# A change to a kernel

A Trainium2 kernel in raw Bass. Each change is traced through the code before it is run; then its result is given, and at the end why.

## The inputs

From the reference program:

~~~python
kernel_name = 'mk_gps_d2_gnn_r8_c6ac77'
~~~

The reference program's inputs, by name, type and shape:

~~~text
x: float32 [1250, 1024]
src: int32 [20000]
dst: int32 [20000]
edge_weight: float32 [20000]
L0_gnn_qmask: float32 [50, 60, 2]
L0_gnn_W1: float32 [1024, 512]
L0_gnn_b1: float32 [512]
L0_gnn_gate_w: float32 [4, 1024, 1]
L0_gnn_gate_b: float32 [4, 1]
L0_mix_Wq: float32 [1024, 1024]
L0_mix_bq: float32 [1024]
L0_mix_Wk: float32 [1024, 1024]
L0_mix_bk: float32 [1024]
L0_mix_Wv: float32 [1024, 1024]
L0_mix_bv: float32 [1024]
L0_mix_Wo: float32 [1024, 1024]
L0_mix_bo: float32 [1024]
L0_ffn_gate: float32 [1024, 8]
L0_ffn_experts_w1: float32 [8, 1024, 512]
L0_ffn_experts_w2: float32 [8, 512, 1024]
L0_ffn_experts_w3: float32 [8, 1024, 512]
L1_gnn_bias: float32 [1024]
L1_mix_q_w: float32 [1024, 1024]
L1_mix_q_b: float32 [1024]
L1_mix_k_w: float32 [1024, 1024]
L1_mix_k_b: float32 [1024]
L1_mix_v_w: float32 [1024, 1024]
L1_mix_v_b: float32 [1024]
L1_mix_o_w: float32 [1024, 1024]
L1_mix_o_b: float32 [1024]
L1_ffn_w_gate: int32 [384, 1024]
L1_ffn_w_up: int32 [384, 1024]
L1_ffn_w_down: int32 [1024, 384]
~~~

## The kernel

This version passes the check below. Parts that the changes do not touch are left out, as marked.

~~~python
from contextlib import contextmanager, ExitStack
import math
import numpy as np
import concourse.bass as bass
from concourse import mybir
F32, F32R, I32, U32, U16, BF16 = (mybir.dt.float32, mybir.dt.float32r, mybir.dt.int32, mybir.dt.uint32,
                                  mybir.dt.uint16, mybir.dt.bfloat16)
ALU = mybir.AluOpType
ACT = mybir.ActivationFunctionType
AX = mybir.AxisListType
P = 128
N = 1250
E = 20000
D = 1024
# ... lines 15 to 18 left out
NT = len(CUTS) - 1
TM = N
PITCH = -(-N // P) * P
TC = 10
# ... lines 23 to 25 left out
EP, EK = 125, 160
NBUCK = TC * TC
# ... lines 28 to 38 left out
        self.sem = sem
# ... lines 40 to 45 left out
class Phase:
# ... lines 47 to 58 left out
    def raises(self, n, order, each=1):
        return Signal(self.sem(n), order, each)
# ... lines 61 to 66 left out
    def sb(self, n, shape, d=F32):
        return self.ctx.enter_context(self.nc.sbuf_tensor(f"{self.tag}_{n}", shape, d))
    def banks(self, count):
        return [self.ctx.enter_context(self.nc.psum_tensor(f"{self.tag}_bank{i}", [P, 512], F32))
# ... lines 71 to 84 left out
class Ahead:
# ... lines 86 to 88 left out
    def load(self, e, w_dram, s):
        e.dma_start(self.raw[:, s], w_dram[self.units[s]]).then_inc(self.loaded[s].sem, 16)
class Weights:
    def __init__(self, raw, kept, scale=None):
        self.raw, self.hi, self.lo, self.scale = raw, kept[:, 0], kept[:, 1], scale
# ... lines 94 to 129 left out
def identity(e, t, consts):
    e.memset(t[:], 1.0).then_inc(consts.sem)
    e.wait_ge(*consts["one"])
    e.affine_select(out=t[:], in_=t[:], compare_op=ALU.is_equal, fill=0.0, base=0,
                    pattern=[[1, P]], channel_multiplier=-1).then_inc(consts.sem)
# ... lines 135 to 143 left out
class Norm:
    def __init__(self, p, chunks=range(TC), rows=rows_of, depth=2):
        self.rows, self.depth = rows, depth
# ... lines 147 to 150 left out
    def at(self, t, c):
        return t[0:self.rows(c), c % self.depth:c % self.depth + 1]
    def moments_of(self, e, x, c):
        r, b = self.rows(c), c % self.depth
        for h in range(2):
            e.bn_stats(self.moments[0:r, b, h], x[:, h * (D // 2):(h + 1) * (D // 2)])
        e.drain()
        e.bn_aggr(self.mean[0:r, b], flat(self.moments[0:r, b]))
        e.drain()
        e.tensor_scalar(self.at(self.ve, c), self.mean[0:r, b, 1:2], EPS, None, ALU.add)
        e.drain()
        e.reciprocal(self.at(self.rv, c), self.at(self.ve, c)).then_inc(self.inverse.sem)
# ... lines 163 to 165 left out
    def scale(self, e, out, x, c):
        y, z, ve = (self.at(t, c) for t in (self.y, self.z, self.ve))
        e.wait_ge(*self.rooted[c])
        e.scalar_tensor_tensor(z, y, ve, y, ALU.mult, ALU.mult)
        e.drain()
        e.tensor_scalar(z, z, -0.5, 1.5, ALU.mult, ALU.add)
        e.drain()
        e.tensor_tensor(y, y, z, ALU.mult)
        e.drain()
        return e.tensor_scalar(out, x, self.mean[0:self.rows(c), c % self.depth, 0:1], y, ALU.subtract, ALU.mult)
class Resident:
# ... lines 177 to 195 left out
    def load(self, e, w_dram, u):
        s = u % self.slots
        if u - self.slots >= self.made:
            e.wait_ge(*self.low[u - self.slots])
        e.dma_start(self.raw[:, s], w_dram[u]).then_inc(self.signals[s].sem, 16)
    def make_high(self, e, u):
        s = u % self.slots
        e.wait_ge(*self.loaded[u])
        e.activation(self.hi[u], self.raw[:, s], ACT.Copy).then_inc(self.high.sem)
# ... lines 205 to 214 left out
def sort_and_embed(nc, xh, xl, x_dram, w_dram, bias_dram, x1, res, dram, idx, pay, spill, raw, then, xa, kept, ps, room, place, lent, xb):
    RING, PB, HR, LR, QC, TR, SHIFT = 4, 12, 3, 4, 16, 4, 17
    NB = 102
# ... lines 218 to 222 left out
    assert all(v * OVER >> SHIFT == v // TP for v in range(N)) and EP < P and EK < 256 and EP < 256 and EK % QC == 0
    with Phase(nc, "em") as p:
        sb = p.sb
        C, U = range(TC), range(KC)
# ... lines 227 to 230 left out
        ld, consts = p.raises("ld", ["bias"], 16), p.raises("consts", ["one", "ident"])
        normed, turned, high, low = (p.raises(n_, C) for n_ in ("normed", "turned", "high", "low"))
        done, evicted, summed = (p.raises(n_, C) for n_ in ("done", "evicted", "summed"))
        PIECES, QS = range(NP), range(EK // QC)
# ... lines 235 to 241 stand in the diff
        keys_in = [p.raises(f"keys_in{b}", range(b, len(QS), TR), 16) for b in range(TR)]
        hot_done, picked, piece_summed = (p.raises(n_, PIECES) for n_ in ("hot_done", "picked", "piece_summed"))
        ranked, local = p.raises("ranked", groups), p.raises("local", groups)
        cnt_out = [p.raises(f"cnt_out{b}", range(b, NP, LR), 16) for b in range(LR)]
        cnt_in, offs = (p.raises(n_, [n_], 16) for n_ in ("cnt_in", "offs"))
        fill = p.raises("fill", range(8), 16)
        beyond, spread, based, shown, found, offset = (p.raises(n_, [n_]) for n_ in (
            "beyond", "spread", "based", "shown", "found", "offset"))
        hot_turned, gathered = p.raises("hot_turned", QS), p.raises("gathered", QS)
        first = Ahead(p, raw.rearrange("p s (h n) -> p (s h) n", n=NH), U, "first")
# ... lines 252 to 256 left out
        ident = sb("ident", [P, P])
        src, dst, wgt = sb("src", [EP, EK], I32), sb("dst", [EP, EK], I32), sb("wgt", [EP, EK])
        hs, hd = sb("hs", [EP, EK], I32), sb("hd", [EP, EK], I32)
        fs, fd, fhs, fhd = sb("fs", [EP, EK]), sb("fd", [EP, EK]), sb("fhs", [EP, EK]), sb("fhd", [EP, EK])
        key, keyb = sb("key", [EP, EK]), sb("keyb", [EP, EK], BF16)
        iob, bid, cid = sb("iob", [P, NB, 4], BF16), sb("bid", [P, 1]), sb("cid", [P, 2 * P], BF16)
        tri, ones, eye = sb("tri", [P, P], BF16), sb("ones", [P, P], BF16), sb("eye", [P, P], BF16)
        hot = room.take([EP, HR, PB, EK], BF16)
        own, lent = sb("loc", [EP + 1, LR - 1, PB, EK], BF16), lent[0:EP + 1].bitcast(BF16)
        loc = lambda i: own[:, i % LR] if i % LR < LR - 1 else lent.rearrange("p (b k) -> p b k", b=PB)
        hot_t = lambda q: raw.bitcast(BF16)[0:NBUCK, (q + 2) % TR, 0:QC * EP]
        rank, cnt, incl = room.take([EP, EK], F32), room.take([NBUCK, EK], BF16), sb("incl", [NBUCK, EK])
        bsi, bhi, blo = sb("bsi", [NBUCK, EK], I32), hs[0:NBUCK], hd[0:NBUCK]
        packs = sb("packs", [P, EK * 4], BF16)
        key_t, gm = packs[:, 0:2 * EP].rearrange("p (h n) -> p h n", n=EP), packs[0:NBUCK].rearrange("p (k f) -> p k f", f=4)
        tot, toti, nch, excl, past = (sb("tot", [NBUCK, 1]), sb("toti", [NBUCK, 1], I32), sb("nch", [NBUCK, 1], BF16),
                                      sb("excl", [NBUCK, 1]), sb("past", [NBUCK, 1]))
        ends = sb("ends", [NBUCK, 2 * P], BF16)
# ... lines 275 to 279 left out
        pos, ob, over, posi, lo7, hi7, idf, hif = fs, fd, wgt, src, hs, hd, fhs, fhd
        px = [two_banks(ps, 2 * b).rearrange("p (k n) -> p k n", n=P) for b in range(2)]
        py, pg = [ps[:, 4 + b] for b in range(2)], two_banks(ps, 6)
        got = pg[0:EP, 0:4 * EK].rearrange("p (k f) -> p k f", f=4)
        part = pg[0:EP, 512:512 + 3 * EK]
        pn = pg[:, 1000:1004]
# ... lines 286 to 289 left out
        def _(e):
            def load(c):
                if c >= RING:
                    e.wait_ge(*x_out[c % RING][c - RING])
                e.dma_start(slot(c)[0:rows_of(c)], x_dram[tokens(c)]).then_inc(x_in[c % RING].sem, 16)
            def load_hot(q):
# ... lines 296 to 307 stand in the diff
            load(3)
            e.wait_ge(*key_turned["high"])
            e.dma_start(dram["key_rows"][0:P], key_t[:, 0]).then_inc(keys_out.sem, 16)
            e.dma_start(dram["key_rows"][P:EK], key_t[0:EK - P, 1]).then_inc(keys_out.sem, 16)
            e.wait_ge(*sconsts["ones"])
            for s in range(8):
                e.dma_start(dram["slots"][:, s * NCH // 2:(s + 1) * NCH // 2], empty[:]).then_inc(fill.sem, 16)
            for c in C:
# ... lines 316 to 323 left out
                if c == 8:
                    e.wait_ge(*offset["offset"])
                    e.dma_start(dram["offs"], off[:]).then_inc(offs.sem, 16)
                if c == 8:
                    e.wait_ge(*gathered[6])
                    ahead.load(e, then, 0)
                if c == 9:
                    for s in (1, 2, 3):
                        e.wait_ge(*gathered[6 + s])
                        ahead.load(e, then, s)
# ... lines 334 to 337 left out
                for i in (2 * c, 2 * c + 1):
                    if i < NP:
                        e.wait_ge(*local[last(i)])
                        e.dma_start(dram["cnts"][i * PB:i * PB + wide(i)],
                                    loc(i)[EP:EP + 1, 0:wide(i)]).then_inc(cnt_out[i % LR].sem, 16)
                if c + RING < TC:
                    load(c + RING)
                if c == GROUPS_AT[-1]:
                    for i in range(NP - LR, NP):
                        e.wait_ge(*cnt_out[i % LR][i])
                    e.dma_start(cnt[:], dram["cnts"][0:NBUCK]).then_inc(cnt_in.sem, 16)
# ... lines 349 to 353 left out
        def _(e):
            identity(e, ident, consts)
            e.memset(tri[:], 1.0)
            e.memset(eye[:], 1.0)
            e.memset(ones[:], 1.0)
            e.memset(empty[:], -1.0).then_inc(sconsts.sem)
            e.wait_ge(*sconsts["ones"])
            e.iota(iob[:], [[1, NB], [0, 4]], base=0, channel_multiplier=0, allow_small_or_imprecise_dtypes=True)
            e.iota(bid[:], [[0, 1]], base=0, channel_multiplier=1, allow_small_or_imprecise_dtypes=True)
            e.iota(cid[:], [[1, 2 * P]], base=0, channel_multiplier=0,
                   allow_small_or_imprecise_dtypes=True).then_inc(sconsts.sem)
            e.affine_select(out=eye[:], in_=eye[:], compare_op=ALU.is_equal, fill=0.0, base=0,
                            pattern=[[1, P]], channel_multiplier=-1)
            e.affine_select(out=tri[:], in_=tri[:], compare_op=ALU.is_gt, fill=0.0, base=0,
                            pattern=[[1, P]], channel_multiplier=-1).then_inc(sconsts.sem)
        @block.tensor
        def _(e):
            def turn(c):
                r, b = rows_of(c), c % 2
                e.wait_ge(*normed[c])
                if c >= 2:
                    e.wait_ge(*low[c - 2])
                for k in U:
                    m = e.transpose(px[b][:, k, 0:r], xn[0:r, b, k * P:(k + 1) * P], ident[0:r, 0:r])
                m.then_inc(turned.sem)
            def count(m):
# ... lines 380 to 382 left out
                if m == 0:
                    e.wait_ge(*key_turned["high"])
                else:
                    e.wait_ge(*local[groups[m - 1]])
                e.matmul(pg[0:EP + 1, 0:3 * EK], tri[0:EP, 0:EP + 1], flat(hot[:, i % HR, 3 * j:3 * j + 3]),
                         start=True, stop=True).then_inc(ranked.sem)
            def add(m):
# ... lines 390 to 392 left out
                a = e.matmul(part, eye[0:EP, 0:EP], flat(loc(i)[0:EP, 3 * j:3 * j + 3]),
                             start=m == 0, stop=m == len(groups) - 1)
                if (i, j) == last(i):
                    a.then_inc(piece_summed.sem)
            def gather(q):
                e.wait_ge(*hot_turned[q])
                for k in range(QC):
# ... lines 400 to 413 stand in the diff
                if c >= 2:
                    e.wait_ge(*evicted[c - 2])
                for k in U:
                    if c == 0:
# ... lines 418 to 428 left out
                    if c == 6 and k == 5:
                        e.wait_ge(*beyond["beyond"])
                        e.matmul(pn[0:NBUCK, 0:1], tri[0:NBUCK, 0:NBUCK], nch[:], start=True, stop=True)
                        e.matmul(pn[:, 1:2], ones[0:NBUCK], nch[:], start=True, stop=True).then_inc(spread.sem)
                    if c == 6 and k == KC - 1:
                        e.wait_ge(*based["based"])
# ... lines 435 to 437 left out
                        gather(GATHER_AT[c][k - KC + 4])
                    if c == 7 and k == 0:
                        e.wait_ge(*shown["shown"])
                        for t in range(2):
# ... lines 442 to 448 stand in the diff
        @block.scalar
        def _(e):
            def split(c):
                r = rows_of(c)
                e.wait_ge(*turned[c])
                e.activation(xh[:, :, tokens(c)], px[c % 2][:, :, 0:r], ACT.Copy).then_inc(high.sem)
            def take(m):
                i, j = groups[m]
                e.wait_ge(*ranked[i, j])
                if j == 0 and i >= LR:
                    e.wait_ge(*piece_summed[i - LR])
                    e.wait_ge(*cnt_out[i % LR][i - LR])
# ... lines 461 to 473 stand in the diff
                    take(m)
                if c + 1 < TC:
                    split(c + 1)
                for m in mine[2:4]:
# ... lines 478 to 485 left out
        def _(e):
            d = e.drain
            def moments_of(c):
                e.wait_ge(*x_in[c % RING][c])
                n.moments_of(e, slot(c)[0:rows_of(c)], c)
            def scale(c):
                r = rows_of(c)
                if c >= 2:
                    e.wait_ge(*turned[c - 2])
                n.scale(e, xn[0:r, c % 2], slot(c)[0:r], c).then_inc(normed.sem)
# ... lines 496 to 500 left out
            def make_hot(i):
# ... lines 502 to 505 left out
                e.tensor_tensor(by4(hot[:, i % HR, 0:wide(i)]), by4(keyb[:].unsqueeze(1).broadcast_to([EP, wide(i), EK])),
                                iob[0:EP, b].unsqueeze(2).broadcast_to([EP, wide(i), EK // 4, 4]),
                                ALU.is_equal).then_inc(hot_done.sem)
            def pick(i):
                e.wait_ge(*local[last(i)])
                o = loc(i)[0:EP, 0:wide(i)]
                e.tensor_tensor(o, o, hot[:, i % HR, 0:wide(i)], ALU.mult).then_inc(picked.sem)
# ... lines 513 to 519 stand in the diff
            e.tensor_scalar(hs[:], fs[:], float(OVER), None, ALU.mult)
            e.tensor_scalar(hd[:], fd[:], float(OVER), None, ALU.mult)
            d()
            e.tensor_scalar(hs[:], hs[:], SHIFT, None, ALU.arith_shift_right)
            e.tensor_scalar(hd[:], hd[:], SHIFT, None, ALU.arith_shift_right)
            d()
            e.tensor_copy(fhs[:], hs[:])
# ... lines 527 to 536 stand in the diff
            e.wait_ge(*sconsts["rows"])
            make_hot(0)
            for u in range(2, 5):
                w.make_low(e, u)
            make_hot(1)
            for u in range(5, KC):
                w.make_low(e, u)
            moments_of(2)
            e.wait_ge(*ld["bias"])
            for c in C:
                r, b = rows_of(c), c % 2
                if c + 1 < TC:
                    split(c + 1)
                if c == 0:
# ... lines 551 to 565 stand in the diff
                    e.wait_ge(*cnt_in["cnt_in"])
                    e.tensor_tensor_scan(incl[:], cnt[:], cnt[:], 0.0, ALU.add, ALU.max)
                    d()
                    e.tensor_scalar(tot[:], incl[:, EK - 1:EK], float(HOME * P), 0.0, ALU.subtract, ALU.max)
# ... lines 570 to 577 left out
                    e.tensor_copy(nch[:], toti[:]).then_inc(beyond.sem)
                    e.tensor_copy(gm[:, :, 0], bhi[:])
                    e.tensor_copy(gm[:, :, 1], blo[:])
                if c == 7:
                    e.wait_ge(*found["found"])
                    e.tensor_copy(bk[:], pn[:, 2:4])
# ... lines 584 to 596 left out
                    e.tensor_scalar(bkb[:], sbf[:], float(TC), float(NBUCK - TC), ALU.is_ge, ALU.mult)
                    e.tensor_scalar(far[:], far[:], float(WB), float(WB * WB), ALU.is_ge, ALU.mult)
# ... lines 599 to 609 left out
                if c == 9:
# ... lines 611 to 615 left out
                    e.scalar_tensor_tensor(ob[:], key[:], -float(HOME * P), ob[:], ALU.mult, ALU.add)
                    d()
                    e.tensor_scalar(over[:], rank[:], float(HOME * P), None, ALU.is_ge)
                    e.scalar_tensor_tensor(pos[:], key[:], float(HOME * P), rank[:], ALU.mult, ALU.add)
# ... lines 620 to 635 left out
                    e.wait_ge(*x1_out[b][c - 2])
                if c == TC - 2:
                    e.wait_ge(*x_out[2][6])
                e.tensor_tensor(x1_of(c)[0:r], py[b][0:r], bias[0:r], ALU.add).then_inc(evicted.sem)
# ... lines 640 to 645 stand in the diff
                    pick(i)
                for i in range(2 * c + 3, min(2 * c + 5, NP)):
                    make_hot(i)
                if c == 7:
# ... lines 650 to 655 stand in the diff
        stored = x_out[0:2] + x1_out
        p.hand_on(*ahead.loaded, *stored, begun)
    return ahead, stored, begun
def project(nc, tag, at, xh, xl, w_dram, base, out, raw, first, more, at_stored, base_stored, then, then_scale, xr, kept, ps, ar):
    SLOTS, MADE, BEGUN = 4, 4, 4
    with Phase(nc, tag) as p:
        C, U, HALVES = range(TC), range(KC), [slice(0, D // 2), slice(D // 2, D)]
# ... lines 663 to 666 left out
        consts = p.raises("consts", ["one", "ident"])
# ... lines 668 to 676 left out
        ident = p.sb("ident", [P, P])
        px = [two_banks(ps, 2 * b).rearrange("p (k n) -> p k n", n=P) for b in range(2)]
        py = [two_banks(ps, 4 + 2 * b) for b in range(2)]
        block = p.block()
        @block.sync
        def _(e):
# ... lines 683 to 694 left out
            for c in C:
# ... lines 696 to 698 left out
                if c == 1:
                    e.wait_ge(*w.low[KC - 1])
                    for s in range(2):
                        ahead.load(e, then, s)
# ... lines 703 to 709 left out
        def _(e):
            identity(e, ident, consts)
        @block.tensor
        def _(e):
            def turn(c):
                r, b = rows_of(c), c % 2
                e.wait_ge(*normed[c])
                if c >= 2:
                    e.wait_ge(*low[c - 2])
                for k in U:
                    m = e.transpose(px[b][:, k, 0:r], xn[0:r, k * P:(k + 1) * P], ident[0:r, 0:r])
                m.then_inc(turned.sem)
            e.wait_ge(*consts["ident"])
            for c in C:
# ... lines 724 to 728 left out
                for k in U if c else U[BEGUN:]:
                    if c == 0 and k >= MADE:
                        e.wait_ge(*w.low[k])
                    if c and k == KC - 2:
                        turn(c - 1)
# ... lines 734 to 749 left out
        def _(e):
            def split_at(c):
                e.wait_ge(*at_in[c % 2][c])
                e.activation(xh[:, :, tokens(c)], ar[:, c % 2, :, 0:rows_of(c)], ACT.Copy).then_inc(at_high.sem)
            def split(c):
# ... lines 755 to 757 left out
                e.activation(xh[:, :, tokens(c)], px[c % 2][:, :, 0:r], ACT.Copy).then_inc(high.sem)
# ... lines 759 to 808 left out
def project_and_count(nc, tag, at, w_dram, bias_dram, res, dram, c16, first, more, at_stored, xr, halves, ps, ox, ar0):
    SLOTS, MADE, HB, HOT, PAIR = 4, 4, TC // 2, 3, 2
    UN = HB * HOME
    with Phase(nc, tag) as p:
        C, U, HALVES = range(TC), range(KC), [slice(0, D // 2), slice(D // 2, D)]
# ... lines 814 to 821 left out
        s_in, b_in, consts = p.raises("s_in", ["slots"], 16), p.raises("b_in", ["bias"], 16), p.raises("consts", ["iota"])
        at_high, at_low = (p.raises(n_, C[1:]) for n_ in ("at_high", "at_low"))
        based, done, summed = (p.raises(n_, C) for n_ in ("based", "done", "summed"))
# ... lines 825 to 842 left out
        py = [two_banks(ps, b) for b in (2, 0)]
# ... lines 844 to 846 left out
        turn = {g: n for n, g in enumerate(groups)}
# ... lines 848 to 856 left out
        def _(e):
# ... lines 858 to 865 left out
            e.dma_start(slots[:], dram["slots"].rearrange("p (c f) -> p c f", f=4)[:, 0:NST]).then_inc(s_in.sem, 16)
# ... lines 867 to 869 left out
            e.dma_start(bias[:], bias_dram.broadcast_to([P, D])).then_inc(b_in.sem, 16)
            for c in range(3):
                load_x(c)
            for c in C:
                if c + 2 < TC:
                    load_at(c + 2)
                if c < WB:
                    e.wait_ge(*added[last_weighed((c, 1))])
                    move(e, dram["wmat"][nodes(c)], wacc[:, c % 2], stored[c % 2].sem)
# ... lines 879 to 888 left out
        def _(e):
            e.iota(iot[:], [[1, P]], base=0, channel_multiplier=0,
                   allow_small_or_imprecise_dtypes=True).then_inc(consts.sem)
# ... lines 892 to 940 left out
        def _(e):
            def split_at(c):
# ... lines 943 to 946 left out
                e.activation(xh[c % 2][:, :, 0:r], ar[c % 2][:, :, 0:r], ACT.Copy).then_inc(at_high.sem)
            def make_real(g):
# ... lines 949 to 952 left out
                e.activation(hr[:, n % PAIR], hd[:, turn[g] % HOT, :, 0:TP], ACT.Copy).then_inc(cast.sem)
            def scale(g, from_, to):
                n = kept[g]
                for u in range(from_, to):
                    c = slot(g) + u
                    a = e.activation(ws[:, n % PAIR, u, 0], hs[:, turn[g] % HOT, u, 0:TP], ACT.Copy,
                                     scale=whi[:, c:c + 1].bitcast(F32))
                if to == UN:
                    a.then_inc(scaled.sem)
            def note(sub):
# ... lines 963 to 965 left out
                e.activation(c16[0:TP, h * HB + f:h * HB + f + nb, nodes(i)], pc[nth[sub] % 2][0:TP, 0:nb, 0:TP],
                             ACT.Copy).then_inc(noted.sem)
            w.make_high(e, 4)
            e.wait_ge(*s_in["slots"])
            for t, field in ((s4, 0), (d4, 1)):
                e.activation(t[:], slots[:, :, field].unsqueeze(2).broadcast_to([P, NST, 4]), ACT.Copy).then_inc(fours.sem)
# ... lines 972 to 991 left out
        def _(e):
# ... lines 993 to 1028 left out
            def rebase(c):
                t = xr[0:rows_of(c), c % 3]
                e.wait_ge(*x_in[c % 3][c])
                e.tensor_tensor(t, t, bias[0:rows_of(c)], ALU.add).then_inc(based.sem)
            def evict(c):
                t = xr[0:rows_of(c), c % 3]
                e.wait_ge(*based[c])
# ... lines 1036 to 1043 left out
            e.wait_ge(*consts["iota"])
# ... lines 1045 to 1074 left out
def graph_overflow(nc, dram, c16, spill):
# ... lines 1076 to 1078 left out
    with Phase(nc, "gb") as p:
        sb, ctx = p.sb, p.ctx
        ld, st = p.raises("ld", ["slots", "wmat", "offc", "offw"], 16), p.raises("st", ["wmat"], 16)
        consts, split, counts = p.raises("consts", ["iota", "zero"]), p.raises("split", ["wlo"]), p.raises("c16", ["c16"])
# ... lines 1083 to 1103 left out
        def turn(e, sem, value):
            e.wait_ge(sem, value)
            e.sem_inc(spare, 1)
        @block.sync
        def _(e):
            with some(e):
                e.dma_start(slots[:], dram["slots"].rearrange("p (c f) -> p c f", f=4)[:, NST:]).then_inc(ld.sem, 16)
# ... lines 1111 to 1118 left out
        def _(e):
            with some(e):
                e.iota(iot[:], [[1, P]], base=0, channel_multiplier=0,
                       allow_small_or_imprecise_dtypes=True).then_inc(consts.sem)
                e.memset(cacc[:, NBUCK * TP:], 0.0)
                e.memset(wacc[:, WB * WB * TP:], 0.0).then_inc(consts.sem)
# ... lines 1125 to 1157 left out
        def _(e):
            with some(e):
# ... lines 1160 to 1165 left out
                e.wait_ge(*consts["zero"])
                e.tensor_copy(cacc[:, 0:NBUCK * TP], counted)
                def hot(i, h):
                    for field, out, sem in ((0, hs, source[h]), (1, hd, target[h])):
                        t = slots[:, bass.ds(i * BODY + h * UN, UN), field]
                        e.tensor_tensor(out[:, h], t.unsqueeze(2).broadcast_to([P, UN, P]),
                                        iot[:].unsqueeze(1).broadcast_to([P, UN, P]), ALU.is_equal).then_inc(sem)
# ... lines 1173 to 1189 left out
                e.tensor_copy(counted, cacc[:, 0:NBUCK * TP]).then_inc(counts.sem)
def attention(nc, tag, xh, xl, at, w_dram, bq_dram, bkv_dram, softly, raw, first, then, xr, xr_free, kept, ps, begun, place, onto, beside=None, taken=(), room=None):
# ... lines 1192 to 1195 left out
    with Phase(nc, tag) as p:
        p.take(*first.loaded, *taken, begun)
        J, C, T = range(PAIRS // 2), range(TC), range(NT)
# ... lines 1199 to 1209 left out
        ld, consts = p.raises("ld", ["bq"], 16), p.raises("consts", [("mask", 0), ("mask", 1), "kv"])
# ... lines 1211 to 1258 left out
        def _(e):
            def load(u):
                n = nth[u]
                if n > SLOTS:
                    e.wait_ge(*low[line[n - SLOTS]])
                e.dma_start(raw[:, n % SLOTS], w_dram[u[0] * 3 + u[1]]).then_inc(loaded[n % SLOTS].sem, 16)
            def load_bias(j):
                e.dma_start(bkv[:], bkv_dram[j:j + 1].broadcast_to([P, 2 * W2])).then_inc(bld.sem, 16)
# ... lines 1267 to 1301 left out
        def _(e):
            for a in range(2):
                for b in range(2):
                    i = e.memset(mask[64 * a:64 * a + 64, 64 * b:64 * b + 64], 1.0 if a == b else 0.0)
                i.then_inc(consts.sem)
                e.wait_ge(*consts["mask", a])
            e.memset(mf[:], 0.0)
            e.memset(kv[:, 0, :, :, W2:KW].bitcast(F32), 1.0)
            e.memset(kv[:, 1, :, :, W2:KW].bitcast(F32), 0.0).then_inc(consts.sem)
# ... lines 1311 to 1313 left out
        def _(e):
# ... lines 1315 to 1349 left out
            def gather(j, c):
                r, s = rows_of(c), chunk_nth[j, c] % RING
                if c == 0:
                    e.wait_ge(*consts["kv"])
# ... lines 1354 to 1417 left out
        def _(e):
            def hi(u):
# ... lines 1420 to 1424 left out
                e.activation(held(0, u), raw[:, nth[u] % SLOTS], ACT.Copy).then_inc(high.sem)
# ... lines 1426 to 1436 left out
            def ask_high(q, t):
# ... lines 1438 to 1441 left out
                e.activation(qh[:, tile(t)], qf[:, tile(t)], ACT.Copy).then_inc(q_high.sem)
            def den(q, t):
                if softly:
# ... lines 1445 to 1448 left out
                    e.activation(dn[n % 2][:, 0:width(t)], num_den(q, t)[1], ACT.Copy, bias=1e-6).then_inc(den_raw.sem)
            def key(j, c):
# ... lines 1451 to 1462 left out
                e.activation(kv[0:r, 0, s, :, 0:W2], f, ACT.Copy).then_inc(kv_high.sem)
            def memory(j):
                e.wait_ge(*m_raw[j])
                e.activation(mh[:, :, 0:MW], mf[:, :, 0:MW], ACT.Copy).then_inc(m_high.sem)
# ... lines 1467 to 1470 left out
            def pairs_high():
                e.wait_ge(*pairs_in["pairs"])
                e.wait_ge(*q_done[B, 2])
                e.activation(oh[:, part], ar[:, part], ACT.Copy).then_inc(at_high.sem)
            def one_high(q):
                e.wait_ge(*at_out[q, 0])
                e.activation(oh[:, q], ats[:, 0:P], ACT.Copy).then_inc(at_high.sem)
# ... lines 1478 to 1541 left out
        def _(e):
# ... lines 1543 to 1571 left out
            def key(j, c):
# ... lines 1573 to 1615 left out
            e.wait_ge(*consts["kv"])
# ... lines 1617 to 1679 left out
EX = 8
TOP = 2
NTILE = (TOP * N + EX * (P - 1)) // P
SEATS = (TC + 1) * P
SPARE = NTILE - (TOP * N + P - 1) // P
HID = 512
# ... lines 1686 to 1688 left out
def graph_layer(nc, tag, g, cnt, dram, zero, seats, res, res_stored, rows, xn, gate_dram, gate, logits, given):
    HOPS, HALF, RING, LATE, JOINT = 4, TC // 2, 4, 2, 3
    HWID = (HALF * TP, HALF * TP)
    K, T = range(HOPS), range(TC)
    ABW = -(-HALF * TP // 4) * 2
    with Phase(nc, tag) as p:
# ... lines 1695 to 1697 left out
        ld, consts = p.raises("ld", ["gb", "gate"], 16), p.raises("consts", ["zero", "one", "ident", "clear", "tri"])
# ... lines 1699 to 1725 left out
        ident, ones = given["ident"], p.sb("ones", [P, P])
# ... lines 1727 to 1741 left out
        def _(e):
            for c in T[:HALF]:
                e.dma_start(g[:, c], dram["x1"][c * TP:c * TP + P]).then_inc(x1_first.sem, 16)
                if c == 0:
                    e.dma_start(flat(gw[:]), dram["gate_w"][0:1].broadcast_to([P, 2 * NH])).then_inc(gld.sem, 16)
            e.dma_start(gb[:], dram["gate_b"].broadcast_to([P, HOPS])).then_inc(ld.sem, 16)
            for c in T[HALF:-1]:
                e.dma_start(g[:, c], dram["x1"][c * TP:c * TP + P]).then_inc(x1s.sem, 16)
            move(e, g[:, TC - 1], dram["x1"][nodes(TC - 1)], x1_last.sem)
            e.wait_ge(*blank["zero"])
            for k in K:
                if k:
                    e.wait_ge(*diag_ready[k - 1, 1])
                    e.dma_start(flat(gw[:]), dram["gate_w"][k:k + 1].broadcast_to([P, 2 * NH])).then_inc(gld.sem, 16)
                if k == 1:
# ... lines 1757 to 1759 left out
                    for c in T[:2 * HALF - 2]:
                        move(e, rows[c], res[nodes(c)], x_in[c].sem)
# ... lines 1762 to 1764 left out
            for c in EARLY:
                e.wait_ge(*added[c])
                move(e, res[nodes(c)], rows[c], x_out[c].sem)
                if c == 2:
                    for f, l in ((0, TC - 2), (1, TC - 1)):
                        e.wait_ge(*x_out[f][f])
                        e.wait_ge(*scaled[f])
                        move(e, rows[l], res[nodes(l)], x_in[l].sem)
        @block.gpsimd
        def _(e):
            e.memset(ga[:], 0.0)
            e.memset(gs[:], 0.0).then_inc(consts.sem)
# ... lines 1777 to 1782 left out
            e.memset(xn, 0.0).then_inc(consts.sem)
            e.memset(given["before"][:, 0], 0.0)
            e.memset(given["ones"][:], 1.0)
            e.memset(given["tri"][:], 1.0).then_inc(consts.sem)
            e.wait_ge(*consts["tri"])
# ... lines 1788 to 1794 left out
        def _(e):
            e.wait_ge(*consts["ident"])
# ... lines 1797 to 1807 left out
            def turn(c):
                e.wait_ge(*scaled[c])
                if c:
                    e.wait_ge(*copied[c - 1])
                for u in range(KC):
                    m = e.transpose(bank[2 + u // 4][:, u % 4 * P:u % 4 * P + TP], xn[0:TP, c, u * P:(u + 1) * P],
                                    ident[0:TP, 0:TP])
                m.then_inc(turned.sem)
# ... lines 1816 to 1870 left out
        def _(e):
# ... lines 1872 to 1882 left out
            for k in K:
                for h in range(2):
                    for s in range(TC + 1):
                        if s < TC:
# ... lines 1887 to 1895 left out
                            if h == 0:
                                if (k, s) == (0, 0):
                                    e.wait_ge(*scales["dis"])
                                e.activation(gh[0:r, s], g[0:r, s], ACT.Copy, scale=dis[0:r, s:s + 1]).then_inc(g_high.sem)
                        if s >= 1:
# ... lines 1901 to 1906 left out
                            e.activation(ah[0:r, b, 0:HWID[h]], af[0:r, (c + 2 * h) % 4, 0:HWID[h]],
                                         ACT.Copy).then_inc(a_high.sem)
# ... lines 1909 to 1928 left out
        def _(e):
# ... lines 1930 to 1937 left out
            e.wait_ge(*consts["zero"])
# ... lines 1939 to 1951 left out
            def spread(o):
# ... lines 1953 to 1968 left out
            def moments_of(c):
                t = rows[c][0:TP, NH:D]
                e.wait_ge(*x_in[c][c])
                e.tensor_tensor(t, t, g[0:TP, c], ALU.add).then_inc(added.sem)
                e.drain()
                norm.moments_of(e, rows[c][0:TP], c)
            def scale(c):
                if c == 0:
                    e.wait_ge(*consts["clear"])
                norm.scale(e, xn[0:TP, c], rows[c][0:TP], c).then_inc(scaled.sem)
            shared = [[d for d in range(HALF) if BANKS[h][d] in BANKS[1 - h]] for h in range(2)]
            rest = [[d for d in range(HALF) if d not in shared[h]] for h in range(2)]
            def aside(s, h, o, k, half):
# ... lines 1982 to 2004 left out
                elif s == LATE + 6:
                    spread(o).then_inc(diag_ready.sem)
# ... lines 2007 to 2077 left out
def route(nc, tag, g, res, gate, logits, seats, seat, answer, share, plan, rows, early, x_in, w_dram, exraw, given, blank):
    with Phase(nc, tag) as p:
        C, U, H, M = range(TC), range(KC), TC - len(x_in), logits.shape[1]
# ... lines 2081 to 2098 left out
        io, step, before, tri, ones, ident = (given[n_] for n_ in ("io", "step", "before", "tri", "ones", "ident"))
        first, shift = p.sb("first", [TP, EX]), p.sb("shift", [TP, EX])
# ... lines 2101 to 2103 left out
        past, jump = p.sb("past", [TP, NTILE, EX]), p.sb("jump", [TP, NTILE, EX])
# ... lines 2105 to 2152 left out
        def _(e):
            def turn(c):
                b = c % 2
                if c >= H:
                    e.wait_ge(*normed[c])
                if c >= M + 2:
                    e.wait_ge(*copied[c - 2])
                for k in U:
                    m = e.transpose(px[b][:, k, 0:TP], xn(c)[0:TP, k * P:(k + 1) * P], ident[0:TP, 0:TP])
                m.then_inc(turned.sem)
# ... lines 2163 to 2199 left out
        def _(e):
            d = e.drain
            def moments_of(c):
                e.wait_ge(*x_in[c - H][c])
                t = rows[c][0:TP, NH:D]
                e.tensor_tensor(t, t, g[0:TP, c], ALU.add).then_inc(added.sem)
                d()
                n.moments_of(e, rows[c][0:TP], c)
            def scale(c):
                e.wait_ge(*cleared[c])
                n.scale(e, xn(c)[0:TP], rows[c][0:TP], c).then_inc(normed.sem)
# ... lines 2211 to 2314 left out
def experts(nc, tag, seats, served, w_dram, plan, raw, units_in, xr, xr_free, raw_, then):
    RING = 6
    STEPS = range(NTILE + 1)
    with Phase(nc, tag) as p:
        T = range(NTILE)
        UP, DOWN = range(KC), range(KC, UNITS)
        line = [(i, u) for s in STEPS for i, part in ((s, UP), (s - 1, DOWN)) for u in part if 0 <= i < NTILE]
        turn = {unit: n for n, unit in enumerate(line)}
# ... lines 2323 to 2330 left out
        consts = p.raises("consts", ["one", "ident"])
# ... lines 2332 to 2339 left out
        ident = p.sb("ident", [P, P])
        pg, pu, ph = (p.ctx.enter_context(nc.psum_tensor(f"{tag}_{n}", [P, HID], F32)) for n in ("pg", "pu", "ph"))
        px = p.ctx.enter_context(nc.psum_tensor(f"{tag}_px", [P, KC, P], F32))
        py = p.ctx.enter_context(nc.psum_tensor(f"{tag}_py", [P, 2, HID], F32))
# ... lines 2344 to 2347 left out
        def _(e):
# ... lines 2349 to 2357 left out
            def load(i, u):
                if i:
                    e.wait_ge(*low[i - 1, u])
                e.dma_start(raw[u], w_dram[bass.ds(units[i] + u, 1)].rearrange("a p n -> p (a n)"),
                            **(dict(cond=news[i] > 0) if i or u < FIRST else {})).then_inc(loaded[u].sem, 16)
# ... lines 2363 to 2510 left out
def serve(nc, tag, xh, xl, served, answer, share, w_dram, bias_dram, bias2_dram, res, raw, first, res_stored, then, xr, served_last, kept, ps, place):
    with Phase(nc, tag) as p:
        C, U = range(TC), range(KC)
        HALVES = [slice(0, D // 2), slice(D // 2, D)]
# ... lines 2515 to 2518 left out
        ld, consts = p.raises("ld", ["bias", "bias2"], 16), p.raises("consts", ["one", "ident"])
# ... lines 2520 to 2531 left out
        ident = p.sb("ident", [P, P])
        px = [two_banks(ps, 2 * b).rearrange("p (k n) -> p k n", n=P) for b in range(2)]
        py = [two_banks(ps, 4 + 2 * b) for b in range(2)]
        block = p.block()
        @block.sync
        def _(e):
            def load(c):
                if c >= 3:
                    e.wait_ge(*x_out[c % 3][c - 3])
                move(e, xr[:, c % 3], res[nodes(c)], x_in[c % 3].sem)
# ... lines 2542 to 2576 left out
        def _(e):
            def turn(c):
                r, b = TP, c % 2
                e.wait_ge(*normed[c])
                if c >= 2:
                    e.wait_ge(*low[c - 2])
                for k in U:
                    m = e.transpose(px[b][:, k, 0:r], xn[0:r, b, k * P:(k + 1) * P], ident[0:r, 0:r])
                m.then_inc(turned.sem)
# ... lines 2586 to 2642 left out
            def scale(c):
                r = TP
                if c >= 2:
                    e.wait_ge(*turned[c - 2])
                n.scale(e, xn[0:r, c % 2], xr[0:r, c % 3], c).then_inc(normed.sem)
# ... lines 2648 to 2684 left out
def gated_mlp(nc, tag, xh, xl, up_dram, down_dram, hc, dtype, scale, res, out, raw, first, res_stored, xr, kept, ps, begun):
    units = 2 * hc
    T, C, U = range(NT), range(TC), range(hc)
    HALVES = [slice(0, D // 2), slice(D // 2, D)]
    with Phase(nc, tag) as p:
# ... lines 2690 to 2712 left out
        def _(e):
            def load(c):
                if c >= 3:
                    e.wait_ge(*stored[c % 3][c - 3])
                e.dma_start(xr[0:rows_of(c), c % 3], res[tokens(c)]).then_inc(x_in[c % 3].sem, 16)
# ... lines 2718 to 2818 left out
def build(nc, io):
    SCALE = 1.0 / 127.0
    dram = lambda n, shape, d=F32: nc.dram_tensor("scratch_" + n, shape, d).ap()
# ... lines 2822 to 2831 left out
    with ExitStack() as ctx:
        sb = lambda n, shape, d=F32: nc.sbuf_tensor(n, shape, d)
        spill = ctx.enter_context(sb("spill", [P, 1], I32))
# ... lines 2835 to 2840 left out
        def halves(layer):
            with sb(f"kept{layer}", [P, 2, 4, D], F32R) as kept, \
                    nc.psum_tensor(f"ps{layer}", [P, 8, D // 2], F32) as ps:
# ... lines 2844 to 2848 left out
        with sb("counts", [P, TC, N], U16) as cnt:
# ... lines 2850 to 2864 left out
            with sb("g", [P, TC, NH]) as g, sb("exlast", [P, UNITS - FIRST, D]) as last, \
                    sb("gate", [P, KC, EX]) as gate, sb("logits", [TP, 3, EX]) as logits, \
                    ExitStack() as more:
                rows = [xr[:, 0], xr[:, 1], xr[:, 2], raw[:, 1], raw[:, 2], last[:, 5], last[:, 6], last[:, 7],
# ... lines 2869 to 2898 left out
def kernel(**a):
# ... lines 2900 to 2912 left out
    ins = dict(
        x=g("x"),
        src=g("src").reshape(EP, EK), dst=g("dst").reshape(EP, EK), edge_weight=g("edge_weight").reshape(EP, EK),
# ... lines 2916 to 2931 left out
    io = {n: nc.dram_tensor("in_" + n, v.shape, mybir.dt.from_np(v.dtype), kind="ExternalInput").ap()
          for n, v in ins.items()}
    io["out"] = nc.dram_tensor("out_y", (N, D), F32, kind="ExternalOutput").ap()
# ... lines 2935 to 2938 left out
~~~

## The check

Each version is built for the chip and then run in the instruction-level simulator with its race detector on. The run must end, and the outputs must be finite and agree with the reference within bounds. A version can fail by a data race, a semaphore race, a deadlock, NaN or inf, wrong values, a read of memory that it has not written, or a refusal by the build. The simulator fills memory that was never written with NaN and refuses most reads of bytes that still belong to an earlier tile.

## Change 1, to the kernel above

~~~diff
--- before.py
+++ after.py
@@ -235,7 +235,7 @@
         wide = lambda i: min(PB, NB - i * PB)
         groups = [(i, j) for i in PIECES for j in range(wide(i) // 3)]
         last = lambda i: (i, wide(i) // 3 - 1)
-        e_in, sconsts = p.raises("e_in", ["src", "dst", "wgt"], 16), p.raises("sconsts", ["ones", "rows", "tri"])
+        e_in, w_in, sconsts = p.raises("e_in", ["src", "dst"], 16), p.raises("w_in", ["wgt"], 16), p.raises("sconsts", ["ones", "rows", "tri"])
         keyed, key_turned, keys_in_rows = (p.raises(n_, o) for n_, o in (
             ("keyed", ["key"]), ("key_turned", ["low", "high"]), ("keys_in_rows", ["key"])))
         keys_out = p.raises("keys_out", ["low", "high"], 16)
@@ -296,12 +296,14 @@
                 if q >= TR:
                     e.wait_ge(*gathered[q - TR])
                 e.dma_start(hot_t(q), dram["keys"][q:q + 1].broadcast_to([NBUCK, QC * EP])).then_inc(keys_in[q % TR].sem, 16)
+            load(0)
+            load(1)
             e.dma_start(src[:], dram["src"]).then_inc(e_in.sem, 16)
             e.dma_start(dst[:], dram["dst"]).then_inc(e_in.sem, 16)
-            e.dma_start(wgt[:], dram["edge_weight"]).then_inc(e_in.sem, 16)
-            load(0)
-            load(1)
-            for u in U:
+            for u in U[:2]:
+                first.load(e, w_dram, u)
+            e.dma_start(wgt[:], dram["edge_weight"]).then_inc(w_in.sem, 16)
+            for u in U[2:]:
                 first.load(e, w_dram, u)
             load(2)
             e.dma_start(bias[:], bias_dram.broadcast_to([P, NH])).then_inc(ld.sem, 16)
@@ -400,14 +402,14 @@
                     m = e.matmul(got[:, q * QC + k], hot_t(q)[:, k * EP:(k + 1) * EP], gm[:, q * QC + k],
                                  start=True, stop=True)
                 m.then_inc(gathered.sem)
+            e.wait_ge(*consts["ident"])
+            turn(0)
+            turn(1)
             e.wait_ge(*sconsts["tri"])
             e.wait_ge(*keyed["key"])
             e.matmul(pg[:, 0:EP], keyb[:, 0:P], eye[0:EP, 0:EP], start=True, stop=True)
             e.matmul(pg[0:EK - P, P:P + EP], keyb[:, P:EK], eye[0:EP, 0:EP], start=True,
                      stop=True).then_inc(keys_in_rows.sem)
-            e.wait_ge(*consts["ident"])
-            turn(0)
-            turn(1)
             for c in C:
                 r, b = rows_of(c), c % 2
                 e.wait_ge(*low[c])
@@ -442,7 +444,9 @@
                             f = e.matmul(pn[:, 2 + t:3 + t], ends[:, t * P:(t + 1) * P], ones[0:NBUCK, 0:1],
                                          start=True, stop=True)
                         f.then_inc(found.sem)
-                if c + 2 < TC:
+                    if c == 7 and k == 2:
+                        turn(c + 1)
+                if c + 2 < TC and c != 6:
                     turn(c + 2)
             e.wait_ge(*q_low["q"])
             query.begin(e, ps, xh, xl).then_inc(begun.sem)
@@ -461,13 +465,13 @@
                 e.activation(flat(loc(i)[:, 3 * j:3 * j + 3]), pg[0:EP + 1, 0:3 * EK], ACT.Copy).then_inc(local.sem)
             n.root(e, 0)
             n.root(e, 1)
-            e.wait_ge(*keys_in_rows["key"])
-            e.activation(key_t[:, 0], pg[:, 0:EP], ACT.Copy).then_inc(key_turned.sem)
-            e.activation(key_t[0:EK - P, 1], pg[0:EK - P, P:P + EP], ACT.Copy).then_inc(key_turned.sem)
             for u in U:
                 w.make_high(e, u)
                 if u == 1:
                     split(0)
+                    e.wait_ge(*keys_in_rows["key"])
+                    e.activation(key_t[:, 0], pg[:, 0:EP], ACT.Copy).then_inc(key_turned.sem)
+                    e.activation(key_t[0:EK - P, 1], pg[0:EK - P, P:P + EP], ACT.Copy).then_inc(key_turned.sem)
             for c in C:
                 mine = range(KC * c, min(KC * c + KC, len(groups))) if c in GROUPS_AT else ()
                 for m in mine[:2]:
@@ -513,7 +517,11 @@
             def turn_hot(q):
                 e.wait_ge(*keys_in[q % TR][q])
                 e.tensor_scalar(hot_t(q), hot_t(q), bid[0:NBUCK, 0:1], None, ALU.is_equal).then_inc(hot_turned.sem)
-            e.wait_ge(*e_in["wgt"])
+            moments_of(0)
+            moments_of(1)
+            scale(0)
+            scale(1)
+            e.wait_ge(*e_in["dst"])
             e.tensor_copy(fs[:], src[:])
             e.tensor_copy(fd[:], dst[:])
             d()
@@ -527,10 +535,6 @@
             e.tensor_copy(fhd[:], hd[:])
             d()
             e.scalar_tensor_tensor(keyb[:], fhd[:], float(TC), fhs[:], ALU.mult, ALU.add).then_inc(keyed.sem)
-            moments_of(0)
-            moments_of(1)
-            scale(0)
-            scale(1)
             w.make_low(e, 0)
             w.make_low(e, 1)
             split(0)
@@ -551,15 +555,6 @@
                     make_hot(2)
                 if c + 2 < TC:
                     scale(c + 2)
-                if c == 6:
-                    e.wait_ge(*spread["spread"])
-                    e.tensor_copy(excl[:], pn[0:NBUCK, 0:1])
-                    e.tensor_copy(spill[:], pn[:, 1:2])
-                    d()
-                    e.tensor_copy(gm[:, :, 2:4], excl[:].unsqueeze(2).broadcast_to([NBUCK, EK, 2])).then_inc(based.sem)
-                    e.tensor_tensor(past[:], excl[:], nch[:], ALU.add)
-                    d()
-                    e.tensor_scalar(ends[:], cid[0:NBUCK], past[:, 0:1], None, ALU.is_ge).then_inc(shown.sem)
                 if c == 5:
                     e.wait_ge(*piece_summed[NP - 1])
                     e.tensor_reduce(rank[:], part.rearrange("p (b k) -> p k b", b=3), AX.X, ALU.add)
@@ -640,6 +635,15 @@
                 e.drain()
                 t = slot(c)[0:r, 0:NH]
                 e.tensor_tensor(t, t, x1_of(c)[0:r], ALU.add).then_inc(summed.sem)
+                if c == 5:
+                    e.wait_ge(*spread["spread"])
+                    e.tensor_copy(excl[:], pn[0:NBUCK, 0:1])
+                    e.tensor_copy(spill[:], pn[:, 1:2])
+                    d()
+                    e.tensor_copy(gm[:, :, 2:4], excl[:].unsqueeze(2).broadcast_to([NBUCK, EK, 2])).then_inc(based.sem)
+                    e.tensor_tensor(past[:], excl[:], nch[:], ALU.add)
+                    d()
+                    e.tensor_scalar(ends[:], cid[0:NBUCK], past[:, 0:1], None, ALU.is_ge).then_inc(shown.sem)
                 if c + 3 < TC:
                     moments_of(c + 3)
                 for i in range(2 * c, min(2 * c + 2, NP)):
@@ -650,6 +654,7 @@
                     e.scalar_tensor_tensor(key[:], fhd[:], float(TC), fhs[:], ALU.mult, ALU.add)
                     e.scalar_tensor_tensor(pay[:, :, 0], fhs[:], -float(TP), fs[:], ALU.mult, ALU.add)
                     e.scalar_tensor_tensor(pay[:, :, 1], fhd[:], -float(TP), fd[:], ALU.mult, ALU.add)
+                    e.wait_ge(*w_in["wgt"])
                     e.tensor_copy(pay[:, :, 2], wgt[:])
                     e.memset(pay[:, :, 3], 0.0)
         assert [c % RING for c in (TC - 2, TC - 1)] == [0, 1] and 6 % RING == 2
~~~

### Trace

1. Hunks in order, all in `sort_and_embed`.
 - Semaphores: `e_in` shrinks to src and dst (final value 32). `w_in` is new (one wait, value 16).
 - Sync queue: `load(0)` and `load(1)` go first, then src, dst, weight units 0 and 1, wgt on `w_in`, and units 2 and up.
 - Tensor start: `turn(0)` and `turn(1)` (px, banks 0 to 3) move ahead of the two key matmuls into pg (bank 6).
 - Tensor loop: the transposes of chunk 8 move from the end of c=6 to c=7, k=2.
 - Scalar start: the two `key_t` copies move behind `make_high(0)`, `make_high(1)` and `split(0)`.
 - Vector start: moments and scale of chunks 0 and 1 come before the key arithmetic, which now waits on `e_in["dst"]`.
 - Vector loop: the spread/based/shown block moves from c=6, after `scale(8)`, to c=5, after `summed`.
 - Pay block: a `w_in["wgt"]` wait is added before `pay[:, :, 2]` is written.

2. Input semaphores. src and dst each add 16, so the dst wait is 32, the sum of both. The Trainium skill's DMA page warns that an intermediate value on a semaphore shared by DMAs in flight proves nothing about one of them; 32 is the whole total, so both have landed. `fs` and `fd` read only src and dst. Among printed lines wgt is read by `e.tensor_copy(pay[:, :, 2], wgt[:])`, now behind the `w_in` wait for 16. Can `over`, which is wgt, be written before that DMA lands? `over` is written under `if c == 9`. The pay copy sits under `if c == 7` on the same Vector queue, and its `w_in` wait comes first. The DMA is therefore finished before the overwrite, and the new signal has one increment and one meaning.

3. Sync queue. Chunks 0 and 1 take the branch without a wait, since `c >= RING` is false for RING=4. `first.load` has no wait either. Nothing on this queue blocks before `key_turned["high"]`, which follows `load(3)`. The increments on each `x_in` and `loaded` semaphore keep their order.

4. Does the new start form a cycle?
 - Vector: `moments_of(0)` needs `x_in[0]`, and `scale(0)` needs `rooted[0]`.
 - Scalar: begins the shown sequence with `n.root(e, 0)` and `n.root(e, 1)`, which need Vector's `inverse` from moments 0 and 1. Both moments come before both scales.
 - Tensor: `turn(0)` needs ident and `normed[0]`, and `turn(1)` needs `normed[1]`. Neither needs keys. It then waits for tri and `keyed`.
 - Vector gives `keyed` after `scale(1)` and `e_in`, with no need of Tensor.
 - Scalar: `make_high(0)`, `make_high(1)`, `split(0)` on `turned[0]`, then `keys_in_rows`.
 - Vector: `make_low(0)`, `make_low(1)` and `split(0)` need only the Scalar work before the `keys_in_rows` wait.
 Every edge points backwards, so the start runs through.

5. PSUM at the start. The key matmuls write pg columns 0 to 124 and 128 to 252, all in bank 6. Scalar reads them after `keys_in_rows`, raised by the second matmul. The next writer of bank 6 is `count(0)`, at columns 0 to 479, which waits `key_turned["high"]`, raised by the later of the two copies. `turn(0)` uses banks 0 and 1 and `turn(1)` banks 2 and 3, so no accumulation in bank 6 is touched. `count(0)` sits in c=0 behind `low[0]`. Scalar reaches the key copies without needing c=0, so that wait resolves.

6. Vector start data. `scale` has drains between its dependent steps, and its result is not read by the key arithmetic. fs, fd, hs and hd are their own tensors. The drain after the src and dst copies is unchanged. `keyb` is still produced before `make_hot(0)`, which also waits `sconsts["rows"]`.

7. The moved block at Vector c=5. It waits `spread`, given by Tensor at c=6, k=5. Can Tensor get there while Vector stands at the end of c=5?
 - End of Tensor c=5: `turn(7)` needs `normed[7]`, from `scale(7)` earlier in Vector c=5, and `low[5]`, from Vector c=4.
 - Tensor c=6: `low[6]` comes from `split(6)` at the top of Vector c=5; `evicted[4]` is older.
 - k=5: `beyond`. The removed nine lines end right before `if c == 5:`, and the `cnt_in` wait and the nch copy follow in that branch. `beyond` is thus raised in c=5, before the moved block.
 - Piece work: Vector c=5 has already waited `piece_summed[NP - 1]`, so no counting remains that would need a later `pick` or `make_hot`.
 The left-out Tensor lines around k 0 to 4 cannot be checked here; the printed waits close without Vector c=6.

8. Data of the moved block. `part` (pg columns 512 to 991) shares bank 7 with pn (columns 1000 to 1003). Vector's reduce of `part` precedes `beyond`, hence precedes the spread matmuls. Vector reads pn after `spread`; meanwhile Tensor works on py and then stops at k=7 on `based`. The reads of pn finish at `d()`, before the `based` increment. gm fields 0 and 1 are written earlier in c=5 on the same queue, and the drain covers them before `based`. `past` reads excl after that drain, and `ends` reads past after another. cid was covered by `sconsts["rows"]`. The matmuls from `ends` wait `shown`, so pn is not rewritten while it is read.

9. `turn(8)` at c=7, k=2. The c=6 tail is skipped by `c != 6`; c=7 still ends with `turn(9)`. The increments on `turned` stay in order 0 to 9, each once. Its waits are `normed[8]`, from `scale(8)` in Vector c=6, and `low[6]`, from Vector c=5. `scale(8)` itself needs `turned[6]`, made at the end of Tensor c=4.

10. Who needs `turned[8]`, and can Tensor be stuck before k=2? Scalar c=7 `split(8)` and then Vector c=7 `split(8)` need it. Tensor c=7 needs `low[7]` (Vector c=6), `evicted[5]` (Vector c=5) and, at k=0, `shown` (now Vector c=5). None comes from Vector c=7. The printed gather uses index `k - KC + 4`, with KC = 8 for D = 1024, so a gather falls at k of 4 or more, after the transposes. Any `hot_turned` given by Vector c=7 after its `split(8)` can therefore still arrive. Vector's `found` comes from k=0.

11. PSUM for `turn(8)`. It writes px[0], banks 0 and 1, while py[1] in bank 5 has an accumulation open. The Trainium skill's PSUM page limits what a starting matmul clears to its own bank and quadrants, so the py sums survive. Scalar's and Vector's reads of chunk 6 in px[0] ended with `low[6]`, because the low part needs the high part first.

12. Last trips. Vector c=7 `scale(9)` needs `turned[7]`, and Tensor's `turn(9)` at the end of c=7 needs `normed[9]` and `low[7]`. Tensor c=8 needs `low[8]`, which follows `turned[8]` from k=2. Sync's waits on `gathered` and `offset` see no new edge. One more semaphore is added; the total in use stands in lines left out.

13. No fault follows from the printed lines. The riskiest change is Vector waiting for `spread` at the end of c=5 while Tensor must enter c=6. It closes with `split(c + 1)` and `scale(c + 2)` at the top of Vector c=5, plus `beyond` in the same trip. The remaining doubt is in left-out Tensor and Vector lines. The forecast is a pass.

Verdict before the run: it passes the check (chance of passing: 86 in 100).

### Result

The version failed with a data race.

~~~text
RaceCondition: Single-core race (core 0)
READ(em_keyb) without proper synchronization with prior op WRITE(em_keyb) which is DVE instruction #27, but this READ is only synchronized with DVE instructions through #26.
Prior Instruction I-1085 : DVE TensorScalarPtr out=[dt.bfloat16@em_keyb_set:[[160, 125], [1, 160]]] in=[dt.float32@em_fhd_set:[[160, 125], [1, 160]], 10, dt.float32@em_fhs_set:[[160, 125], [1, 160]]] op0=AluOpType.mult reverse0=False op1=AluOpType.add reverse1=False apply_transpose=False is_tensor_scalar_addr=False is_scalar_tensor_tensor=True is_tensor_tensor_scan=False negate_second_output=False  update:S[em_keyed]++1
Current Instruction I-1093 : DVE TensorTensor wait:S[em_sconsts]>=2 out=[dt.bfloat16@counts_set+6144:[[12500, 125], [1, 1920]]] in=[dt.bfloat16@em_keyb_set:[[160, 125], [0, 12], [1, 160]], dt.bfloat16@em_iob_set:[[408, 125], [4, 12], [0, 40], [1, 4]]] op=AluOpType.is_equal  update:S[em_hot_done]++1
~~~

## Trying a fix

The message names two Vector instructions. The `scalar_tensor_tensor` that writes `em_keyb` and raises `em_keyed` is DVE #27. The `tensor_tensor` of `make_hot(0)` reads `em_keyb`, raises `em_hot_done`, and is ordered only through #26. Its own wait, `em_sconsts` at 2, comes from gpsimd and says nothing of #27. Before the change, `moments_of(0)`, `moments_of(1)`, `scale(0)` and `scale(1)` stood between write and read, and their drains finished the write. The change moved those four calls in front of the key arithmetic. The printed lines between are now `make_low(0)` to `split(0)` and the rows wait, and by the message nothing there completes #27. Step 6 checked queue order only. A repair is a drain after the write and before `make_hot(0)`. Placed before the rows wait, it leaves the `keyed` signal and the early low parts untouched. The other moved block carries its own drains between write and read.

~~~diff
--- before.py
+++ after.py
@@ -539,4 +539,5 @@
             w.make_low(e, 1)
             split(0)
+            d()
             e.wait_ge(*sconsts["rows"])
             make_hot(0)
~~~

The drain completes the write of `keyb` before `make_hot(0)` reads it, and it covers `make_hot(1)` as well. It waits only for Vector work already issued, so it adds no edge between engines and no semaphore count or space. The remaining risk is a fault that this early race hid: the `spread` wait at the end of c=5 or `turn(8)` inside c=7, both beside left-out lines. The printed waits there close, so a pass is likely. Chance of passing: 86 in 100.

The patched version passed the check.

The run confirms that one `d()` before `make_hot(0)` ends the race and that no second fault stood behind it in the check; the patched version was not run on a chip. The patch cures the fault and keeps every moved block. No further place to mend shows in the printed lines.

## Why change 1 failed

The rule that decides the case comes from the message: program order on Vector does not cover a read after a write.

Before the change the pair had the drains of the four moved calls between them. There was likely a second cover: Scalar waited for `keys_in_rows`, which Tensor raises after waiting for `keyed`, before `w.make_high(e, 0)`, on whose result `w.make_low(e, 0)` presumably waits. The change moved both.

The added `d()` is a real cure: the Trainium skill's PSUM page says a drain instruction waits for the engine to go fully idle.

Chip harm is unclear and not run. The skill's VectorE page measured stale same-engine reads between consecutive instructions, but one intervening Vector operation removed them. `make_low` and `split` run on this queue, so stale data is unlikely, though that measurement is no guarantee for this case.

The trace in hindsight. The forecast was wrong at step 6. It noted that "`keyb` is still produced before `make_hot(0)`" and closed on that. This took issue order on the Vector queue for completion. It checked the drains inside `scale` for their own chain, but never asked which drain followed the `keyb` write once the four calls had moved above it.

The diff showed this directly. In the key arithmetic the last `d()` stands before `e.scalar_tensor_tensor(keyb[:], ...)`, and the deleted calls were what came after it. The kernel's own habit of a `d()` between dependent Vector steps marked the gap.

Step 4 listed the new Scalar order, with `make_high(0)`, `make_high(1)` and `split(0)` before the `keys_in_rows` wait, and used it only to exclude a cycle. The same list shows that Scalar's early signals no longer follow `keyed`, so waits on them cannot order the read.

Step 13 then named a possible deadlock as the riskiest point and missed this pair. Its sentences "No fault follows from the printed lines" and "The remaining doubt is in left-out Tensor and Vector lines" were false, since the printed diff shows that no printed drain was left between the pair. The patched version passed with the `spread` block and `turn(8)` where the change put them, so that deadlock did not occur.

To carry over. When a change moves a block that contains drains, or a cross-engine wait, out from between a Vector write and a later Vector read, look for a drain or semaphore path that still separates that pair; queue order alone does not.
